# A change to a kernel

A Trainium2 kernel in raw Bass. Each change is traced through the code before it is run; then its result is given, and at the end why.

## The inputs

From the reference program:

~~~python
kernel_name = 'mk_vit_tower_cls_d2_tok_img768_r4_0fd8e4'
~~~

The reference program's inputs, by name, type and shape:

~~~text
x: float32 [128, 3, 64, 64]
cls_tok: float32 [1, 1, 192]
L0_tok_W: float32 [192, 768]
L0_tok_b: float32 [192]
L0_attn_w_qkv: float32 [192, 2304]
L0_attn_scale: float32 [12]
L0_attn_w_out: float32 [768, 192]
L0_attn_b_out: float32 [192]
L0_ffn_w_in: float32 [1024, 192]
L0_ffn_g_in: float32 [192]
L0_ffn_w_out: float32 [192, 512]
L0_ffn_g_out: float32 [512]
L1_attn_Wqkv: float32 [192, 576]
L1_attn_bqkv: float32 [576]
L1_attn_Wb1: float32 [192, 128]
L1_attn_Wb2: float32 [128, 60]
L1_attn_temperature: float32 [1]
L1_attn_Wproj: float32 [192, 192]
L1_attn_bproj: float32 [192]
L1_attn_ln_w: float32 [192]
L1_attn_ln_b: float32 [192]
L1_attn_mn_w: float32 [16]
L1_attn_mn_b: float32 [16]
L1_ffn_W1: float32 [128, 192]
L1_ffn_b1: float32 [128]
L1_ffn_W2: float32 [192, 128]
L1_ffn_b2: float32 [192]
L1_ffn_Wo: float32 [192, 192]
L1_ffn_bo: float32 [192]
L1_ffn_gamma: float32 [192]
L1_ffn_beta: float32 [192]
~~~

## The kernel

This version passes the check below. Parts that the changes do not touch are left out, as marked.

~~~python
from contextlib import ExitStack
import numpy as np
import concourse.bass as bass
from concourse import mybir
F32 = mybir.dt.float32
BF16 = mybir.dt.bfloat16
ALU = mybir.AluOpType
ACT = mybir.ActivationFunctionType
X = mybir.AxisListType.X
IMAGES, CHANNELS, SIDE = 128, 3, 64
PATCH = 16
GRID = SIDE // PATCH
TOKENS = GRID * GRID + 1
EMBED = 192
PER = 7
ROWS = PER * TOKENS
GROUPS = -(-IMAGES // PER)
LAST_IMAGE = IMAGES - PER
STRIPS = PER * CHANNELS * GRID
CHUNKS = CHANNELS * PATCH * PATCH // 128
HALF = EMBED // 2
HEADS = 12
HEAD0 = 64
INNER = HEADS * HEAD0
QTILES = INNER // 128
KEEP = int(TOKENS * 0.75)
DROP = TOKENS - 1 - KEEP
HIDDEN0 = 512
HEAD1 = EMBED // HEADS
HIDDEN1 = 128
GATES = 5
SINE_ORDER = 6
STAGES = 5
STEPS = GROUPS + STAGES - 1
BIG = float(2.0 ** 100)
FILLER = -float(2.0 ** 110)
ROUND = 1.5 * 2.0 ** 23
EPS = 1e-5
EPS_RMS = 1e-6
EPS_QUANT = 1e-5
EPS_DEN = 1e-6
C_IDENT, C_SCORE, C_BLOCK, C_CAUSAL, C_KIND, C_PARITY = 0, 128, 256, 384, 512, 640
C_WIDTH = 642
def constant_table():
    t = np.zeros((128, C_WIDTH), np.float32)
    image = np.arange(ROWS) // TOKENS
    same = image[:, None] == image[None, :]
    t[:, C_IDENT:C_IDENT + 128] = np.eye(128)
    t[:ROWS, C_SCORE:C_SCORE + ROWS] = np.where(same, np.where(np.eye(ROWS, dtype=bool), BIG, 0.0), -BIG)
# ... lines 50 to 52 left out
    t[1, C_KIND:C_KIND + ROWS] = np.arange(ROWS) % TOKENS == 0
    t[:, C_PARITY] = np.arange(128) % 32 < HEAD1
    t[:, C_PARITY + 1] = np.arange(128) % 32 >= HEAD1
    return t
def sine_coefficients():
    w = np.sqrt((np.cos(np.pi * (np.arange(64) + 0.5) / 64) + 1) / 2)
    c = np.polyfit(w * w, np.sqrt(2) * np.sin(np.pi * w) / (2 * w), SINE_ORDER)
    return [float(x / 4.0 ** (SINE_ORDER - n)) for n, x in enumerate(c)]
def build(nc, a, table, out):
    ctx = ExitStack()
    with ctx:
        def sb(name, shape, dt=F32):
            return ctx.enter_context(nc.sbuf_tensor(name, shape, dt))
        def sem(name):
            return ctx.enter_context(nc.semaphore(name))
        consts = sb("consts", [128, C_WIDTH])
        ident = consts[:, C_IDENT:C_IDENT + 128]
        block_mask = consts[0:ROWS, C_BLOCK:C_BLOCK + ROWS]
        causal_mask = consts[0:ROWS, C_CAUSAL:C_CAUSAL + ROWS]
# ... lines 72 to 134 left out
        ROWLEN = TOKENS + 8 - DROP - 1
# ... lines 136 to 189 left out
        relu_qk = sb("relu_qk", [HALF, 4, ROWS])
        feat_qk = sb("feat_qk", [HALF, 4, ROWS])
        feat_k = sb("feat_k", [HALF, 2, 2, ROWS])
        tanh_hid = sb("tanh_hid", [HIDDEN1, ROWS])
        hidT = sb("hidT", [HIDDEN1, ROWS])
        tanh_par = sb("tanh_par", [ROWS, HEADS, GATES])
        wave = sb("wave", [ROWS, HEADS])
        wave_sq = sb("wave_sq", [ROWS, HEADS])
        poly = sb("poly", [ROWS, 2, HEADS])
        amp = sb("amp", [ROWS, 2, HEADS])
        amps = sb("amps", [ROWS, HEADS])
        sine = sb("sine", [ROWS, HEADS])
        sine_sq = sb("sine_sq", [ROWS, HEADS])
        cosine = sb("cosine", [ROWS, HEADS])
        overlap = sb("overlap", [ROWS, HEADS])
        tanh_over = sb("tanh_over", [ROWS, HEADS])
        tanh_int = sb("tanh_int", [ROWS, HEADS])
        v_raw = sb("v_raw", [ROWS, HEADS, HEAD1])
        v1 = sb("v1", [ROWS, HEADS, HEAD1 + 1])
        weightsT = sb("weightsT", [ROWS, HEADS, ROWS])
        den = sb("den", [ROWS, HEADS])
        den_inv = sb("den_inv", [ROWS, HEADS])
        ratio = sb("ratio", [ROWS, HEADS, HEAD1])
        ratio_sum = sb("ratio_sum", [ROWS, HEADS])
        centred = sb("centred", [ROWS, HEADS, HEAD1])
        centred_sq = sb("centred_sq", [ROWS, HEADS, HEAD1])
        sq_sum = sb("sq_sum", [ROWS, HEADS])
        spread_h = sb("spread_h", [ROWS, HEADS])
        rstd_h = sb("rstd_h", [ROWS, HEADS])
        att1 = sb("att1", [ROWS, HEADS, HEAD1])
        att1T = sb("att1T", [HALF + 1, 2, ROWS])
        h3 = sb("h3", [ROWS, 2, EMBED])
        stats3 = sb("stats3", [ROWS, 6])
        moments3 = sb("moments3", [ROWS, 2])
        spread3 = sb("spread3", [ROWS, 1])
        rstd3 = sb("rstd3", [ROWS, 1])
        norm3 = sb("norm3", [ROWS, EMBED])
        norm3T = sb("norm3T", [HALF + 1, 2, ROWS])
        hid1T = sb("hid1T", [HIDDEN1, ROWS])
# ... lines 229 to 238 left out
        pad = sb("pad", [128, 1])
        bank = {n: [ctx.enter_context(nc.psum_tensor(f"bank_{n}{i}", [128, 512], F32)) for i in range(2)]
                for n in ("embed", "att", "ffn", "lin")}
        E0, E1 = bank["embed"]
        A0, A1 = bank["att"]
        M0, M1 = bank["ffn"]
        L0, L1 = bank["lin"]
        step_names = """
            strips_cut patches0 patches1 patchT0 patchT1 embedded h0_copied h0_biased stats0 moments0 spread0 rstd0
            norm0 norm0_turned norm0T v_half0 v_half1 v_copied0 v_copied1
            qk_done0 qk_done1 qk_done2 qk_copied0 qk_copied1 qk_copied2
            dots01 dots23 packed0 packed1 packed2 packed3 shifted expd probs
            widened0 widened1 widened2 turned0 turned1 turned2 probsT0 probsT1 probsT2 att_done0 att_done1 att_copied0 att_copied1
            proj0 h1
            moments1 rstd1 unit_in half_c2 big_in int_in in_turned in_copied gate_done up_done tanh_gate
            product scaled square_sum mean_square rms_inv big_out int_out out_turned out_copied down_done h2
            stats2 moments2 rstd2 norms2 norms_turned norms_copied qk1 hid relu_qk feat_q feat_k_all feat_k
            tanh_hid hidT params tanh_par overlap tanh_over tanh_int v1
            a_done01 a_done2 a_masked0 a_masked1 a_masked2 num centred centred_sq sq_sum rstd_h
            att1 att1_turned att1_copied proj1 h3
            moments3 rstd3 norm3 norm3_turned norm3_copied hid1 hid1_copied h3_beta out4 out4_copied
            moments4 rstd4 scaled4 result
        """.split()
        S = {n: sem("s_" + n) for n in step_names}
        RUN = {n: sem("run_" + n) for n in "v_att v_in v_out v_lin v_last p_ffn p_lin p_gate p_head p_last".split()}
        strips_in = [sem("strips_in0"), sem("strips_in1")]
        stored = [sem("stored0"), sem("stored1")]
        ld_const, ld_tok, ld_qkv, ld_ffn, ld_lin, ld_late = (sem("ld_" + n) for n in
                                                            ("const", "tok", "qkv", "ffn", "lin", "late"))
        setup_pe, setup_turned, setup_dve, setup_sums, setup_ternary, setup_act, setup_pool, setup_row = (
            sem("setup_" + n) for n in ("pe", "turned", "dve", "sums", "ternary", "act", "pool", "row"))
        ready = sem("ready")
        READY = 2
        block = ctx.enter_context(nc.Block())
        def after(eng, semaphore, count):
            if not isinstance(count, int) or count > 0:
                eng.wait_ge(semaphore, count)
        def chain_of(eng, semaphore, links):
            count = [0]
            def then(g, instruction):
                count[0] = count[0] % links + 1
                instruction.then_inc(semaphore, 1)
                eng.wait_ge(semaphore, g * links + count[0])
            return then
        def iterations(eng, run):
            first = STAGES - 1 + (STAGES - 1) % 2
            end = first + (GROUPS - first) // 2 * 2
            for i in range(first):
                run(i, i % 2, [0 <= i - n < GROUPS for n in range(STAGES)])
            with eng.Fori(0, (end - first) // 2) as pair:
                run(2 * pair + first, 0, [True] * STAGES)
                run(2 * pair + (first + 1), 1, [True] * STAGES)
            for i in range(end, STEPS):
                run(i, i % 2, [0 <= i - n < GROUPS for n in range(STAGES)])
        def in_turn(i, parity, active, steps):
            for stage, step in steps:
                if active[stage]:
                    step(i - stage, (parity + stage) % 2)
        def row(ap):
            return ap.rearrange("(o n) -> o n", o=1)
        def parts(tile, n):
            return tile[:, 0:n * ROWS].rearrange("p (n r) -> p n r", n=n)
        @block.sync
        def _(sp):
            all_strips = a["x"].rearrange("b c (y r) w -> (b c y) (r w)", r=PATCH)
            def load(semaphore, dst, src):
                sp.dma_start(dst, src).then_inc(semaphore, 16)
            def load_column(semaphore, dst, src):
                sp.dma_start(dst, src, allow_slow_non_contiguous=True).then_inc(semaphore, 16)
            def load_strips(g, p):
                after(sp, S["strips_cut"], g - 1)
                first = g * PER if not isinstance(g, int) else min(g * PER, LAST_IMAGE)
                sp.dma_start(strips[:, p].rearrange("s r w -> s (r w)"),
                             all_strips[bass.ds(first * CHANNELS * GRID, STRIPS), :]).then_inc(strips_in[p], 16)
            load(ld_const, consts[:, :], table)
            load(ld_tok, w_tok_raw[:, :, :], a["L0_tok_W"].rearrange("(k p) n -> p k n", k=2))
# ... lines 315 to 329 left out
            load(ld_lin, b_p1[:, :], row(a["L1_attn_bproj"]))
            for h in range(HALF // HEAD1):
                load_column(ld_lin, mn_wb[h * HEAD1:(h + 1) * HEAD1, 0:1], a["L1_attn_mn_w"].rearrange("(n o) -> n o", o=1))
                load_column(ld_lin, mn_wb[h * HEAD1:(h + 1) * HEAD1, 1:2], a["L1_attn_mn_b"].rearrange("(n o) -> n o", o=1))
            load(ld_lin, w1_raw[:, :], a["L1_ffn_W1"])
            load(ld_lin, w2_raw[:, :, :], a["L1_ffn_W2"].rearrange("(k p) n -> p k n", k=2))
# ... lines 336 to 350 left out
            for g in range(2, 4):
                load_strips(g, g % 2)
            with sp.Fori(2, GROUPS // 2) as pair:
                load_strips(2 * pair, 0)
                load_strips(2 * pair + 1, 1)
            load_strips(GROUPS - 1, (GROUPS - 1) % 2)
        @block.gpsimd
        def _(pool):
# ... lines 359 to 363 left out
            eps_ln, eps_rms = gain_eps[0:ROWS, 6:7], gain_eps[0:ROWS, 7:8]
            pool.memset(eps_head[:, :], HEAD1 * EPS)
            for n, c in enumerate(sine_coefficients()):
                pool.memset(sine_terms[:, n, :], c)
            pool.memset(pad_pool[:, :], 0.0)
            pool.memset(patchT[:, :, :], 0.0)
            pool.memset(scores[:, :, :], FILLER)
            pool.memset(v1[:, :, :], 1.0)
            pool.memset(norms2T[:, :, :], 1.0)
            pool.memset(att1T[:, :, :], 1.0)
# ... lines 374 to 381 left out
            def rstd(g, chain, rstd_ready, var, spread, rstd_out, eps):
                chain(g, pool.tensor_tensor(spread, var, eps, ALU.add))
                pool.tensor_tensor(rstd_out, spread, minus_half[0:ROWS, 0:spread.shape[1]], ALU.pow) \
                    .then_inc(rstd_ready, 1)
            def p_strips(g, p):
                pool.wait_ge(strips_in[p], 16 * (g // 2 + 1) if isinstance(g, int) else 8 * (g - p) + 16)
                after(pool, S["patches1"], g)
                pool.tensor_tensor(pad_pool[:, :], pad_pool[:, :], ones[:, 0:1], ALU.mult)
                pool.tensor_copy(patches[:, :, :].rearrange("p x (r c) -> p x r c", r=PATCH),
                                 strips[:, p].rearrange("p r (x c) -> p x r c", x=GRID)).then_inc(S["strips_cut"], 1)
            def p_rstd0(g, p):
                pool.wait_ge(S["moments0"], g + 1)
                rstd(g, chain_of(pool, S["spread0"], 1), S["rstd0"], moments0[:, 1:2], spread0[:, :], rstd0[:, :], eps_ln)
            def p_h0(g, p):
                pool.wait_ge(S["norm0"], g + 1)
                pool.tensor_tensor(h0[:, p], h0[:, p], b_o0[:, :], ALU.add).then_inc(S["h0_biased"], 1)
            def p_rstd1(g, p):
                pool.wait_ge(S["moments1"], g + 1)
                in_chain(g, pool.tensor_tensor(spread1[:, 0:1], moments1[:, 1:2], gain1, ALU.mult))
                rstd(g, in_chain, S["rstd1"], spread1[:, 0:1], spread1[:, 1:2], rstd1[:, :], eps1)
            def p_rms(g, p):
                pool.wait_ge(S["square_sum"], g + 1)
                rstd(g, chain_of(pool, S["mean_square"], 1), S["rms_inv"], square_sum[:, :], mean_square[:, :], rms_inv[:, :], eps_rms)
            def p_scaled(g, p):
                pool.wait_ge(S["product"], g + 1)
                pool.tensor_tensor(scaled[:, :], product[:, :], g_out[:, :], ALU.mult).then_inc(S["scaled"], 1)
            def p_rstd2(g, p):
                pool.wait_ge(S["moments2"], g + 1)
                norms_chain(g, pool.tensor_tensor(spread2[:, 0], moments2[:, 1:2].to_broadcast([ROWS, 2]), gain2, ALU.mult))
                rstd(g, norms_chain, S["rstd2"], spread2[:, 0], spread2[:, 1], rstd2[:, :], eps2)
            def p_feat_k(g, p):
                pool.wait_ge(S["feat_k_all"], g + 1)
                for odd in range(2):
                    keep = consts[0:HALF, C_PARITY + odd:C_PARITY + odd + 1].unsqueeze(2).to_broadcast([HALF, 2, ROWS])
                    last = pool.tensor_tensor(feat_k[:, odd], feat_qk[:, 2:4, :], keep, ALU.mult)
                last.then_inc(S["feat_k"], 1)
# ... lines 418 to 433 left out
            def p_centred_sq(g, p):
                pool.wait_ge(S["centred"], g + 1)
                pool.tensor_tensor(centred_sq[:, :, :], centred[:, :, :], centred[:, :, :], ALU.mult) \
                    .then_inc(S["centred_sq"], 1)
            def p_rstd_h(g, p):
                pool.wait_ge(S["sq_sum"], g + 1)
                rstd(g, chain_of(pool, RUN["p_head"], 1), S["rstd_h"], sq_sum[:, :], spread_h[:, :], rstd_h[:, :], eps_head[0:ROWS, :])
            def p_rstd3(g, p):
                pool.wait_ge(S["moments3"], g + 1)
                rstd(g, last_chain, S["rstd3"], moments3[:, 1:2], spread3[:, :], rstd3[:, :], eps_ln)
            def p_h3_beta(g, p):
                pool.wait_ge(S["h3"], g + 1)
                pool.tensor_tensor(h3_beta[:, :], h3[:, p], beta[:, :], ALU.add).then_inc(S["h3_beta"], 1)
            def p_rstd4(g, p):
                pool.wait_ge(S["moments4"], g + 1)
                rstd(g, last_chain, S["rstd4"], moments4[:, 1:2], spread4[:, :], rstd4[:, :], eps_ln)
# ... lines 450 to 454 left out
        def _(dve):
            done = [0]
            def link(instruction):
                done[0] += 1
                instruction.then_inc(setup_dve, 1)
                dve.wait_ge(setup_dve, done[0])
# ... lines 461 to 517 left out
            def stats(g, chain, stats_tile, moments, moments_ready, src):
                chain(g, dve.bn_stats(stats_tile[:, :], src))
                dve.memset(pad[0:ROWS, :], 0.0)
                dve.bn_aggr(moments[:, :], stats_tile[:, :]).then_inc(moments_ready, 1)
            def v_h0(g, p):
                dve.wait_ge(S["embedded"], g + 1)
                dve.tensor_tensor(h0[:, p], E0[0:ROWS, 0:EMBED], start[:, :], ALU.add).then_inc(S["h0_copied"], 1)
            def v_stats0(g, p):
                dve.wait_ge(S["h0_copied"], g + 1)
                stats(g, chain_of(dve, S["stats0"], 1), stats0, moments0, S["moments0"], h0[:, p])
            def v_norm0(g, p):
                dve.wait_ge(S["rstd0"], g + 1)
                after(dve, S["norm0_turned"], g)
                dve.tensor_scalar(norm0[:, :], h0[:, p], moments0[:, 0:1], rstd0[:, 0:1],
                                  ALU.subtract, ALU.mult).then_inc(S["norm0"], 1)
            def v_pack(f, src):
                def step(g, p):
                    dve.wait_ge(dots[f // 2], g + 1)
                    place = QTILES * (f % 2) + 3 * (f // 2)
                    dve.tensor_reduce(scores[:, place:place + 3, TOKENS - 1::-1],
                                      src[0:ROWS, 0:3 * ROWS].rearrange("p (h b j) -> p h j b", h=3, b=PER),
                                      X, ALU.max).then_inc(packed[f], 1)
# ... lines 540 to 548 left out
            def v_drop(g, p):
                dve.memset(pad[0:ROWS, :], 0.0)
                for h in range(HEADS):
                    last = dve.match_replace(kept[:, h, :], top[:, h, :], scores[:, h, :], BIG)
                att_chain(g, last)
# ... lines 554 to 561 left out
            def v_probs(g, p):
                dve.wait_ge(S["expd"], g + 1)
                att_chain(g, dve.tensor_reduce(exp_sum[:, :], expd[:, :, :], X, ALU.add))
                att_chain(g, dve.reciprocal(exp_inv[:, :], exp_sum[:, :]))
                dve.tensor_tensor(probs[:, :, :], expd[:, :, ::-1],
                                  exp_inv[:, :].unsqueeze(2).to_broadcast([ROWS, HEADS, TOKENS]),
                                  ALU.mult).then_inc(S["probs"], 1)
            def masked(turned, mask, dst, ready_sem, src):
                def step(g, p):
                    dve.wait_ge(turned, g + 1)
                    dve.tensor_tensor(dst, parts(src, 4)[0:ROWS], mask.unsqueeze(1).to_broadcast([ROWS, 4, ROWS]),
                                      ALU.mult).then_inc(ready_sem, 1)
                return step
# ... lines 575 to 584 left out
            def v_h1(g, p):
                dve.wait_ge(S["h0_biased"], g + 1)
                dve.wait_ge(S["proj0"], g + 1)
                dve.tensor_tensor(h1[:, p], A1[0:ROWS, 0:EMBED], h0[:, p], ALU.add).then_inc(S["h1"], 1)
            def v_u_in(g, p):
# ... lines 590 to 592 left out
                in_chain(g, dve.scalar_tensor_tensor(u_in[:, :], h1[:, p], moments1[:, 0:1], g_in[:, :],
                                                      ALU.subtract, ALU.mult))
                in_chain(g, dve.tensor_reduce(umax_in[:, :], u_in[:, :], X, ALU.max, apply_absolute_value=True))
            def v_big_in(g, p):
                dve.wait_ge(S["rstd1"], g + 1)
# ... lines 598 to 608 left out
            def v_gated(g, p):
                dve.wait_ge(S["tanh_gate"], g + 1)
                out_chain(g, dve.scalar_tensor_tensor(gated[:, :], tanh_gate[:, :], 1.0, M1[0:ROWS, :], ALU.add, ALU.mult))
                dve.wait_ge(S["up_done"], g + 1)
                dve.tensor_tensor(product[:, :], M0[0:ROWS, :], gated[:, :], ALU.mult).then_inc(S["product"], 1)
            def v_big_out(g, p):
                dve.wait_ge(S["scaled"], g + 1)
                out_chain(g, dve.tensor_reduce(umax_out[:, :], scaled[:, :], X, ALU.max, apply_absolute_value=True))
                dve.wait_ge(S["rms_inv"], g + 1)
                out_chain(g, dve.tensor_scalar(row_gain[:, :], rms_inv[:, :], half_c2[:, 0:1], None, ALU.mult))
# ... lines 619 to 624 left out
            def v_h2(g, p):
                dve.wait_ge(S["down_done"], g + 1)
                dve.scalar_tensor_tensor(h2[:, p], M0[0:ROWS, 0:EMBED], unit_out[:, 0:1], h1[:, p],
                                         ALU.mult, ALU.add).then_inc(S["h2"], 1)
            def v_stats2(g, p):
                dve.wait_ge(S["h2"], g + 1)
                stats(g, chain_of(dve, S["stats2"], 1), stats2, moments2, S["moments2"], h2[:, p])
            def v_norms2(g, p):
                dve.wait_ge(S["rstd2"], g + 1)
                for n in range(2):
                    last = dve.tensor_scalar(norms2[:, n], h2[:, p], moments2[:, 0:1], rstd2[:, n:n + 1],
                                             ALU.subtract, ALU.mult)
                last.then_inc(S["norms2"], 1)
            def v_hidT(g, p):
                dve.wait_ge(S["tanh_hid"], g + 1)
                dve.scalar_tensor_tensor(hidT[:, :], tanh_hid[:, :], 1.0, L0[:, 0:ROWS], ALU.add, ALU.mult) \
                    .then_inc(S["hidT"], 1)
            def v_feat(g, p):
                dve.wait_ge(S["relu_qk"], g + 1)
                for n, ready_sem in ((2, S["feat_k_all"]), (0, S["feat_q"])):
                    dve.scalar_tensor_tensor(feat_qk[:, n:n + 2, :], exp_qk[:, n:n + 2, :], 1.0, relu_qk[:, n:n + 2, :],
                                             ALU.min, ALU.add).then_inc(ready_sem, 1)
            def v_v1(g, p):
                dve.wait_ge(S["tanh_int"], g + 1)
                dve.scalar_tensor_tensor(v1[:, :, 0:HEAD1], tanh_int[:, :].unsqueeze(2).to_broadcast([ROWS, HEADS, HEAD1]), 3.0,
                                         v_raw[:, :, :], ALU.add, ALU.mult).then_inc(S["v1"], 1)
            def v_ratio(g, p):
                num = L0[0:ROWS, 0:HEADS * (HEAD1 + 1)].rearrange("p (h d) -> p h d", h=HEADS)
                dve.wait_ge(S["num"], g + 1)
                lin_chain(g, dve.tensor_scalar(den[:, :], num[:, :, HEAD1], 2.0, 2 * EPS_DEN, ALU.mult, ALU.add))
                lin_chain(g, dve.reciprocal(den_inv[:, :], den[:, :]))
                lin_chain(g, dve.tensor_tensor(ratio[:, :, :], num[:, :, 0:HEAD1],
                                               den_inv[:, :].unsqueeze(2).to_broadcast([ROWS, HEADS, HEAD1]), ALU.mult))
                lin_chain(g, dve.tensor_reduce(ratio_sum[:, :], ratio[:, :, :], X, ALU.add))
                dve.scalar_tensor_tensor(centred[:, :, :], ratio_sum[:, :].unsqueeze(2).to_broadcast([ROWS, HEADS, HEAD1]),
                                         -1.0 / HEAD1, ratio[:, :, :], ALU.mult, ALU.add).then_inc(S["centred"], 1)
            def v_sq_sum(g, p):
                dve.wait_ge(S["centred_sq"], g + 1)
                dve.tensor_reduce(sq_sum[:, :], centred_sq[:, :, :], X, ALU.add).then_inc(S["sq_sum"], 1)
            def v_att1(g, p):
                dve.wait_ge(S["rstd_h"], g + 1)
                dve.tensor_tensor(att1[:, :, :], centred[:, :, :],
                                  rstd_h[:, :].unsqueeze(2).to_broadcast([ROWS, HEADS, HEAD1]), ALU.mult) \
                    .then_inc(S["att1"], 1)
            def v_h3(g, p):
                dve.wait_ge(S["proj1"], g + 1)
                dve.tensor_tensor(h3[:, p], L0[0:ROWS, 256:256 + EMBED], h2[:, p], ALU.add).then_inc(S["h3"], 1)
            def v_stats3(g, p):
                dve.wait_ge(S["h3"], g + 1)
                stats(g, last_chain, stats3, moments3, S["moments3"], h3[:, p])
            def v_norm3(g, p):
                dve.wait_ge(S["rstd3"], g + 1)
                dve.tensor_scalar(norm3[:, :], h3[:, p], moments3[:, 0:1], rstd3[:, 0:1],
                                  ALU.subtract, ALU.mult).then_inc(S["norm3"], 1)
# ... lines 679 to 694 left out
            packed = [S["packed0"], S["packed1"], S["packed2"], S["packed3"]]
            v_causal = [masked(t, causal_mask, weightsT[:, 4 * f:4 * f + 4, :], m, src) for f, (t, m, src) in enumerate(
                ((S["a_done01"], S["a_masked0"], L1), (S["a_done01"], S["a_masked1"], L0), (S["a_done2"], S["a_masked2"], L1)))]
            iterations(dve, lambda i, parity, active: in_turn(i, parity, active, [
                (4, v_stats3), (3, v_stats2), (4, v_norm3), (3, v_norms2),
# ... lines 700 to 706 left out
        def _(act):
            copied = [0]
            def evac(dst, src, turned):
                act.wait_ge(setup_turned, turned)
                act.copy(dst, src).then_inc(setup_act, 1)
                copied[0] += 1
            for k in range(0, CHUNKS, 2):
                evac(w_tok[:, k:k + 2, :], (E0 if k % 4 == 0 else E1)[:, 0:2 * EMBED].rearrange("p (k n) -> p k n", k=2), k // 2 + 1)
            evac(w1[0:HALF, :, :], L0[0:HALF, 0:2 * HIDDEN1].rearrange("p (k n) -> p k n", k=2), 4)
            evac(wo[:, :, :], L1[0:HALF, 0:2 * EMBED].rearrange("p (k n) -> p k n", k=2), 5)
            for n in range(4):
# ... lines 718 to 725 left out
            act.wait_ge(ready, READY)
            def copy_step(waits, dst, src, done_sem):
                def step(g, p):
                    for w in waits:
                        act.wait_ge(w, g + 1)
                    act.copy(dst, src).then_inc(done_sem, 1)
                return step
# ... lines 733 to 741 left out
            def a_norm0T(g, p):
                act.wait_ge(S["norm0_turned"], g + 1)
                act.copy(norm0T[:, :, :], parts(E1, 2)[0:HALF]).then_inc(S["norm0T"], 1)
            def a_v(n):
                def step(g, p):
                    act.wait_ge((S["v_half0"], S["v_half1"])[n], g + 1)
                    if n == 0:
                        after(act, S["att_done1"], g - 1)
                    act.copy(v0[:, p, n * 384:(n + 1) * 384], (E0, E1)[n][0:ROWS, 0:384]) \
                        .then_inc((S["v_copied0"], S["v_copied1"])[n], 1)
                return step
            def a_qk(n):
                def step(g, p):
                    act.wait_ge((S["qk_done0"], S["qk_done1"], S["qk_done2"])[n], g + 1)
                    if n == 0:
                        after(act, S["dots23"], g - 1)
                    act.copy(qkT[:, p, 4 * n:4 * n + 4, :], parts((E0, E1, E0)[n], 4)) \
                        .then_inc((S["qk_copied0"], S["qk_copied1"], S["qk_copied2"])[n], 1)
                return step
            def a_exp(g, p):
                act.wait_ge(S["shifted"], g + 1)
                act.activation(expd[:, :, :], shifted[:, :, :], ACT.Exp, scale=-1.0).then_inc(S["expd"], 1)
            a_probsT = [copy_step([(S["turned0"], S["turned1"], S["turned2"])[f]], probsT[:, 4 * f:4 * f + 4, :],
                                  parts((A0, A1, A0)[f], 4)[0:ROWS], (S["probsT0"], S["probsT1"], S["probsT2"])[f]) for f in range(3)]
            a_att = [copy_step([(S["att_done0"], S["att_done1"])[n]], att0T[:, 3 * n:3 * n + 3, :], parts((A1, A0)[n], 3),
                               (S["att_copied0"], S["att_copied1"])[n]) for n in range(2)]
            def a_int_in(g, p):
                act.wait_ge(S["big_in"], g + 1)
                act.activation(int_in[:, :], big_in[:, :], ACT.Copy, bias=-ROUND).then_inc(S["int_in"], 1)
            a_in_T = copy_step([S["in_turned"]], int_inT[:, :, :],
                               M0[:, :].bitcast(BF16)[0:HALF, 0:256].rearrange("p (k n) -> p k n", k=2)[:, :, 0:ROWS],
                               S["in_copied"])
            def a_tanh_gate(g, p):
                act.wait_ge(S["gate_done"], g + 1)
                act.wait_ge(S["unit_in"], g + 1)
                act.activation(tanh_gate[:, :], M1[0:ROWS, :], ACT.Tanh, scale=unit_in[:, 0:1]).then_inc(S["tanh_gate"], 1)
            def a_square(g, p):
                act.wait_ge(S["product"], g + 1)
                act.wait_ge(S["half_c2"], g + 1)
                act.activation(squares[:, :], product[:, :], ACT.Square, scale=half_c2[:, 1:2],
                               accum_out=square_sum[:, :]).then_inc(S["square_sum"], 1)
            def a_int_out(g, p):
                act.wait_ge(S["big_out"], g + 1)
                act.activation(int_out[:, :], big_out[:, :], ACT.Copy, bias=-ROUND).then_inc(S["int_out"], 1)
            a_out_T = copy_step([S["out_turned"]], int_outT[:, :, :],
                                M1[:, :].bitcast(BF16)[:, 0:512].rearrange("p (k n) -> p k n", k=4)[:, :, 0:ROWS],
                                S["out_copied"])
            a_norms_T = copy_step([S["norms_turned"]], norms2T[0:HALF, :, :], parts(L0, 4)[0:HALF], S["norms_copied"])
            def a_qk1(g, p):
                act.wait_ge(S["qk1"], g + 1)
                act.activation(exp_qk[:, :, :], parts(L1, 4)[0:HALF], ACT.Exp)
                act.activation(relu_qk[:, :, :], parts(L1, 4)[0:HALF], ACT.Relu).then_inc(S["relu_qk"], 1)
            def a_tanh_hid(g, p):
                act.wait_ge(S["hid"], g + 1)
                act.activation(tanh_hid[:, :], L0[:, 0:ROWS], ACT.Tanh, scale=0.5)
                act.copy(v_raw[:, :, :], L0[0:ROWS, 128:128 + EMBED].rearrange("p (h d) -> p h d", h=HEADS)) \
                    .then_inc(S["tanh_hid"], 1)
            def a_tanh_par(g, p):
                act.wait_ge(S["params"], g + 1)
                act.activation(tanh_par[:, :, :], L0[0:ROWS, 384:384 + HEADS * GATES].rearrange("p (h n) -> p h n", n=GATES),
                               ACT.Tanh).then_inc(S["tanh_par"], 1)
            def a_interference(g, p):
                act.wait_ge(S["overlap"], g + 1)
                act.activation(tanh_over[:, :], overlap[:, :], ACT.Tanh, scale=0.25).then_inc(S["tanh_over"], 1)
                act.wait_ge(S["tanh_over"], g + 1)
                act.activation(tanh_int[:, :], tanh_over[:, :], ACT.Tanh, scale=temp[:, 0:1]).then_inc(S["tanh_int"], 1)
            a_att1_T = copy_step([S["att1_turned"]], att1T[0:HALF, :, :], parts(L1, 2)[0:HALF], S["att1_copied"])
            a_norm3_T = copy_step([S["norm3_turned"]], norm3T[0:HALF, :, :], parts(M1, 2)[0:HALF], S["norm3_copied"])
            def a_hid1(g, p):
                act.wait_ge(S["hid1"], g + 1)
                act.activation(hid1T[:, :], M0[:, 0:ROWS], ACT.Relu).then_inc(S["hid1_copied"], 1)
            def a_store(g, p):
                act.wait_ge(S["result"], g + 1)
                if isinstance(g, int) and g == GROUPS - 1:
                    first = (GROUPS - 1) * PER
                    n = (IMAGES - first) * TOKENS
                    act.dma_start(out[first * TOKENS:IMAGES * TOKENS, :], result[ROWS - n:ROWS, p]).then_inc(stored[p], 16)
                else:
                    act.dma_start(out[bass.ds(g * ROWS, ROWS), :], result[:, p]).then_inc(stored[p], 16)
            iterations(act, lambda i, parity, active: in_turn(i, parity, active, [
                (0, a_patchT(0, E0, S["patches0"], S["patchT0"])), (0, a_patchT(1, E1, S["patches1"], S["patchT1"])),
                (4, a_norm3_T), (3, a_norms_T), (4, a_hid1), (3, a_tanh_hid), (3, a_qk1),
                (0, a_norm0T), (3, a_tanh_par), (0, a_v(0)), (0, a_v(1)), (4, a_store), (3, a_interference), (1, a_exp),
                (0, a_qk(0)), (2, a_int_in), (2, a_in_T), (0, a_qk(1)), (2, a_tanh_gate), (0, a_qk(2)),
                (1, a_probsT[0]), (1, a_probsT[1]), (1, a_probsT[2]), (2, a_square), (1, a_att[0]), (1, a_att[1]),
                (2, a_int_out), (2, a_out_T), (3, a_att1_T),
            ]))
            act.wait_ge(stored[0], 16 * ((GROUPS + 1) // 2))
            act.wait_ge(stored[1], 16 * (GROUPS // 2))
        @block.tensor
        def _(pe):
            def turn(dst, src, identity):
                return pe.transpose(dst, src, identity)
            pe.wait_ge(ld_const, 16)
            pe.wait_ge(ld_tok, 48)
            for k in range(0, CHUNKS, 2):
                if k == 4:
                    pe.wait_ge(setup_act, 1)
                for j in range(2):
                    for e in range(2):
                        last = turn((E0 if k % 4 == 0 else E1)[:, j * EMBED + e * HALF:j * EMBED + (e + 1) * HALF],
                                    w_tok_raw[:, e, (k + j) * 128:(k + j + 1) * 128], ident[0:HALF, 0:HALF])
                last.then_inc(setup_turned, 1)
            pe.wait_ge(ld_lin, 16 * 25)
            for k in range(2):
                last = turn(L0[0:HALF, k * HIDDEN1:(k + 1) * HIDDEN1], w1_raw[:, k * HALF:(k + 1) * HALF], ident)
            last.then_inc(setup_turned, 1)
            for k in range(2):
                for e in range(2):
                    last = turn(L1[0:HALF, k * EMBED + e * HALF:k * EMBED + (e + 1) * HALF],
                                wo_raw[:, e, k * HALF:(k + 1) * HALF], ident[0:HALF, 0:HALF])
            last.then_inc(setup_turned, 1)
            pe.wait_ge(setup_pool, 1)
            pe.wait_ge(setup_sums, 1)
            pe.matmul(M0[:, 0:2], ones[:, :], abs_sums[:, :], start=True, stop=True).then_inc(setup_pe, 1)
            pe.wait_ge(setup_ternary, 1)
            for n in range(4):
                if n >= 2:
                    pe.wait_ge(setup_act, 3 + 2 + n - 1)
                for k in range(2):
                    for j in range(2):
                        last = turn((A0, A1)[n % 2][:, :].bitcast(BF16)[0:HALF, k * 256 + j * 128:k * 256 + (j + 1) * 128],
                                    w_in_q[:, 2 * n + j, k * HALF:(k + 1) * HALF], ident_b[:, :])
                last.then_inc(setup_turned, 1)
            for n in range(2):
                pe.wait_ge(setup_act, 3 + 2 + 3 + n)
                for k in range(2):
                    for e in range(2):
                        last = turn((A0, A1)[n % 2][:, :].bitcast(BF16)[:, k * EMBED + e * HALF:k * EMBED + (e + 1) * HALF],
                                    w_out_q[:, e, (2 * n + k) * 128:(2 * n + k + 1) * 128], ident_b[0:HALF, 0:HALF])
                last.then_inc(setup_turned, 1)
            pe.wait_ge(setup_act, 3 + 2)
            for bank_tile, c0, c1 in ((L0, 0, 384), (L1, 384, 576)):
                for k in range(2):
                    pe.matmul(bank_tile[0:1, 0:c1 - c0], ln_wb[:, k, 1:2], w_qkv1_raw[:, k, c0:c1], start=k == 0, stop=k == 1)
# ... lines 877 to 884 left out
            last.then_inc(setup_pe, 1)
            pe.matmul(M1[0:ROWS, 0:EMBED], token_kind, start_rows[:, :], start=True, stop=True)
            pe.wait_ge(setup_row, 3)
            pe.matmul(M1[0:ROWS, EMBED:2 * EMBED], ones[0:1, 0:ROWS], b2o_row[:, :], start=True, stop=True) \
                .then_inc(setup_pe, 1)
            pe.wait_ge(ready, READY)
            pe.wait_ge(ld_qkv, 32)
            pe.wait_ge(ld_late, 16 * 10)
            def t_patches(n, bank_tile, freed, done_sem):
                def step(g, p):
                    pe.wait_ge(S["strips_cut"], g + 1)
                    after(pe, freed, g)
                    dst = bank_tile[:, 0:STRIPS * GRID].rearrange("p (s x) -> p s x", x=GRID)
                    for x in range(GRID):
                        last = turn(dst[:, :, x], patches[:, x, 128 * n:128 * (n + 1)], ident[0:STRIPS, 0:STRIPS])
                    last.then_inc(done_sem, 1)
                return step
            def t_embed(g, p):
                pe.wait_ge(S["patchT0"], g + 1)
                pe.wait_ge(S["patchT1"], g + 1)
                for k in range(CHUNKS):
                    last = pe.matmul(E0[0:ROWS, 0:EMBED], patchT[:, k, :], w_tok[:, k, :], start=k == 0, stop=k == CHUNKS - 1)
                last.then_inc(S["embedded"], 1)
            def t_norm0(g, p):
                pe.wait_ge(S["norm0"], g + 1)
                for k in range(2):
                    last = turn(parts(E1, 2)[0:HALF, k], norm0[:, k * HALF:(k + 1) * HALF], ident[0:ROWS, 0:ROWS])
                last.then_inc(S["norm0_turned"], 1)
            def t_v(n):
                def step(g, p):
                    pe.wait_ge(S["norm0T"], g + 1)
                    if n == 0:
                        pe.wait_ge(S["h0_copied"], g + 1)
                    for k in range(2):
                        last = pe.matmul((E0, E1)[n][0:ROWS, 0:384], norm0T[:, k, :],
                                         w_qkv0[:, k, 2 * INNER + n * 384:2 * INNER + (n + 1) * 384], start=k == 0, stop=k == 1)
                    last.then_inc((S["v_half0"], S["v_half1"])[n], 1)
                return step
            def t_qk(n):
                def step(g, p):
                    pe.wait_ge((S["v_copied0"], S["v_copied1"], S["qk_copied0"])[n], g + 1)
                    for j in range(4):
                        for k in range(2):
                            tile = 4 * n + j
                            last = pe.matmul(parts((E0, E1, E0)[n], 4)[:, j], w_qkv0[:, k, tile * 128:(tile + 1) * 128],
                                             norm0T[:, k, :], start=k == 0, stop=k == 1)
                    last.then_inc((S["qk_done0"], S["qk_done1"], S["qk_done2"])[n], 1)
                return step
            def t_dots(n):
                def step(g, p):
                    if n == 0:
                        pe.wait_ge(S["qk_copied2"], g + 1)
                        after(pe, S["att_copied1"], g)
                        after(pe, S["h1"], g)
                    else:
                        pe.wait_ge(S["packed0"], g + 1)
                        pe.wait_ge(S["packed1"], g + 1)
                    dst = [parts(A0, 3)[0:ROWS], parts(A1, 3)[0:ROWS]]
                    for odd in range(2):
                        pe.matmul(dst[odd], ident_b[0:ROWS, 0:ROWS],
                                  score_mask_b[:, :].unsqueeze(1).to_broadcast([ROWS, 3, ROWS]),
                                  start=True, stop=False, skip_group_check=True)
                    for j in range(3):
                        for odd in range(2):
                            r, tile = HEAD0 * odd, 3 * n + j
                            last = pe.matmul(dst[odd][:, j], qkT[r:r + HEAD0, p, tile, :],
                                             qkT[r:r + HEAD0, p, QTILES + tile, :],
                                             start=False, stop=j == 2, skip_group_check=True)
                    last.then_inc((S["dots01"], S["dots23"])[n], 1)
                return step
            def t_probs(f):
                def step(g, p):
                    pe.wait_ge((S["widened0"], S["widened1"], S["widened2"])[f], g + 1)
                    if f == 2:
                        pe.wait_ge(S["probsT0"], g + 1)
                    for j in range(4):
                        last = turn(parts((A0, A1, A0)[f], 4)[0:ROWS, j], wide[:, 4 * f + j].rearrange("p b j -> p (b j)"),
                                    ident[0:ROWS, 0:ROWS])
                    last.then_inc((S["turned0"], S["turned1"], S["turned2"])[f], 1)
                return step
            def t_att0(n):
                def step(g, p):
                    pe.wait_ge(S["probsT2"], g + 1)
                    if n == 0:
                        pe.wait_ge(S["v_copied1"], g + 1)
                    dst = parts((A1, A0)[n], 3)
                    for j in range(3):
                        for odd in range(2):
                            tile = 3 * n + j
                            head = 2 * tile + odd
                            last = pe.matmul(dst[64 * odd:64 * odd + 64, j], v0[:, p, head * HEAD0:(head + 1) * HEAD0],
                                             probsT[:, QTILES * odd + tile, :], start=True, stop=True)
                    last.then_inc((S["att_done0"], S["att_done1"])[n], 1)
                return step
# ... lines 979 to 985 left out
            def t_int_in(g, p):
# ... lines 987 to 989 left out
                for k in range(2):
                    last = turn(M0[:, :].bitcast(BF16)[0:HALF, k * 128:k * 128 + ROWS],
                                int_in[:, k * HALF:(k + 1) * HALF], ident_b[0:ROWS, 0:ROWS])
                last.then_inc(S["in_turned"], 1)
# ... lines 994 to 1002 left out
            def t_int_out(g, p):
                pe.wait_ge(S["int_out"], g + 1)
                for k in range(4):
                    last = turn(M1[:, :].bitcast(BF16)[:, k * 128:k * 128 + ROWS],
                                int_out[:, k * 128:(k + 1) * 128], ident_b[0:ROWS, 0:ROWS])
                last.then_inc(S["out_turned"], 1)
            def t_down(g, p):
                pe.wait_ge(S["out_copied"], g + 1)
                for k in range(4):
                    last = pe.matmul(M0[0:ROWS, 0:EMBED], int_outT[:, k, :], w_out[:, k, :], start=k == 0, stop=k == 3)
                last.then_inc(S["down_done"], 1)
            def t_norms2(g, p):
                pe.wait_ge(S["norms2"], g + 1)
                after(pe, S["h3"], g)
                for n in range(2):
                    for k in range(2):
                        last = turn(parts(L0, 4)[0:HALF, 2 * n + k], norms2[:, n, k * HALF:(k + 1) * HALF],
                                    ident[0:ROWS, 0:ROWS])
                last.then_inc(S["norms_turned"], 1)
            def t_lin_in(g, p):
                pe.wait_ge(S["norms_copied"], g + 1)
                for k in range(2):
                    rows = HALF + 1 - k
                    pe.matmul(L0[0:ROWS, 128:128 + EMBED], norms2T[0:rows, 2 + k, :],
                              w_qkv1[0:rows, k, 2 * EMBED:3 * EMBED], start=k == 0, stop=k == 1)
                for k in range(2):
                    last = pe.matmul(L0[:, 0:ROWS], w_g1[:, k, :], norms2T[0:HALF, k, :], start=k == 0, stop=k == 1)
                last.then_inc(S["hid"], 1)
                for j in range(4):
                    for k in range(2):
                        rows = HALF + 1 - k
                        last = pe.matmul(parts(L1, 4)[0:HALF, j], w_qkv1[0:rows, k, j * HALF:(j + 1) * HALF],
                                         norms2T[0:rows, 2 + k, :], start=k == 0, stop=k == 1)
                last.then_inc(S["qk1"], 1)
            def t_params(g, p):
                pe.wait_ge(S["hidT"], g + 1)
                pe.matmul(L0[0:ROWS, 384:384 + HEADS * GATES], hidT[:, :], w_g2[:, :, :].rearrange("p h n -> p (h n)"),
                          start=True, stop=True).then_inc(S["params"], 1)
            def t_lin(quadrants, done_sem):
                def step(g, p):
                    if 0 in quadrants:
                        pe.wait_ge(S["feat_q"], g + 1)
                        pe.wait_ge(S["feat_k"], g + 1)
                        pe.wait_ge(S["tanh_par"], g + 1)
                    else:
                        pe.wait_ge(S["a_masked0"], g + 1)
                    for t in range(2):
                        for odd in range(2):
                            for q in quadrants:
                                last = pe.matmul(parts((L1, L0, L1)[q], 4)[0:ROWS, 2 * t + odd],
                                                 feat_k[32 * q:32 * q + 32, odd, t, :], feat_qk[32 * q:32 * q + 32, t, :],
                                                 start=True, stop=True)
                    last.then_inc(done_sem, 1)
                return step
            def t_num(g, p):
                pe.wait_ge(S["a_masked1"], g + 1)
                pe.wait_ge(S["a_masked2"], g + 1)
                pe.wait_ge(S["a_masked0"], g + 1)
                pe.wait_ge(S["v1"], g + 1)
                for q in range(3):
                    for t in range(2):
                        for odd in range(2):
                            head = 6 * t + 2 * q + odd
                            last = pe.matmul(L0[0:ROWS, head * (HEAD1 + 1):(head + 1) * (HEAD1 + 1)],
                                             weightsT[:, 4 * q + 2 * t + odd, :], v1[:, head, :], start=True, stop=True)
                last.then_inc(S["num"], 1)
            def t_att1(g, p):
                pe.wait_ge(S["att1"], g + 1)
                flat = att1[:, :, :].rearrange("p h d -> p (h d)")
                for k in range(2):
                    last = turn(parts(L1, 2)[0:HALF, k], flat[:, k * HALF:(k + 1) * HALF], ident[0:ROWS, 0:ROWS])
                last.then_inc(S["att1_turned"], 1)
            def t_proj1(g, p):
                pe.wait_ge(S["att1_copied"], g + 1)
                for k in range(2):
                    rows = HALF + 1 - k
                    last = pe.matmul(L0[0:ROWS, 256:256 + EMBED], att1T[0:rows, k, :], w_p1[0:rows, k, :],
                                     start=k == 0, stop=k == 1)
                last.then_inc(S["proj1"], 1)
            def of_stage2(count):
                return min(count, GROUPS) if isinstance(count, int) else count
            def t_norm3(g, p):
                pe.wait_ge(S["norm3"], g + 1)
                after(pe, S["out4_copied"], g)
                pe.wait_ge(S["out_copied"], of_stage2(g + 2))
                for k in range(2):
                    last = turn(parts(M1, 2)[0:HALF, k], norm3[:, k * HALF:(k + 1) * HALF], ident[0:ROWS, 0:ROWS])
                last.then_inc(S["norm3_turned"], 1)
            def t_hid1(g, p):
                pe.wait_ge(S["norm3_copied"], g + 1)
                pe.wait_ge(S["h2"], of_stage2(g + 2))
                for k in range(2):
                    rows = HALF + 1 - k
                    last = pe.matmul(M0[:, 0:ROWS], w1[0:rows, k, :], norm3T[0:rows, k, :], start=k == 0, stop=k == 1)
                last.then_inc(S["hid1"], 1)
            def t_out4(g, p):
                pe.wait_ge(S["hid1_copied"], g + 1)
                pe.matmul(M1[0:ROWS, 0:EMBED], hid1T[:, :], w2o[:, :], start=True, stop=True).then_inc(S["out4"], 1)
            iterations(pe, lambda i, parity, active: in_turn(i, parity, active, [
                (1, t_dots(0)), (0, t_patches(0, E0, S["qk_copied2"], S["patches0"])),
                (0, t_patches(1, E1, S["qk_copied1"], S["patches1"])), (4, t_norm3), (3, t_norms2), (1, t_dots(1)),
                (0, t_embed), (4, t_hid1), (3, t_lin_in), (4, t_out4), (0, t_norm0), (3, t_params),
                (0, t_v(0)), (0, t_v(1)), (0, t_qk(0)), (3, t_lin((0, 1), S["a_done01"])), (2, t_int_in), (0, t_qk(1)), (2, t_gate),
                (0, t_qk(2)), (1, t_probs(0)), (1, t_probs(1)), (3, t_lin((2,), S["a_done2"])), (1, t_probs(2)), (3, t_num),
                (1, t_att0(0)), (1, t_att0(1)), (2, t_int_out), (3, t_att1), (1, t_proj0), (2, t_down), (3, t_proj1),
            ]))
def kernel(**inputs):
    import concourse.bacc as bacc
    from concourse.bass_utils import run_bass_kernel_spmd
    nc = bacc.Bacc("TRN2", target_bir_lowering=False, num_devices=1)
    arrays, handles = {}, {}
    for name, value in inputs.items():
        arrays[name] = np.ascontiguousarray(value)
        handles[name] = nc.dram_tensor(name, arrays[name].shape, F32, kind="ExternalInput").ap()
    arrays["constants"] = constant_table()
    table = nc.dram_tensor("constants", arrays["constants"].shape, F32, kind="ExternalInput").ap()
    out = nc.dram_tensor("out", (IMAGES, TOKENS, EMBED), F32, kind="ExternalOutput").ap()
    build(nc, handles, table, out.rearrange("b t n -> (b t) n"))
    return run_bass_kernel_spmd(nc, [arrays], core_ids=[0]).results[0]["out"]
~~~

## The check

Each version is built for the chip and then run in the instruction-level simulator with its race detector on. The run must end, and the outputs must be finite and agree with the reference within bounds. A version can fail by a data race, a semaphore race, a deadlock, NaN or inf, wrong values, a read of memory that it has not written, or a refusal by the build. The simulator fills memory that was never written with NaN and refuses most reads of bytes that still belong to an earlier tile. The race detector takes semaphore waits and drains, with what follows from them, as order. Queue order serves between TensorE's matmuls and transposes, except in the row-tile case below; on another engine it does not order a compute instruction's write after an earlier compute instruction's read, whatever the distance. It also counts as data races, when nothing orders them, two engines on one PSUM bank and 32-partition quadrant, reads included; two matmuls from different row tiles of one tiling mode into one bank and quadrant; and two Pool instructions in which different Q7 cores both read or both write the same 16 partitions, the cores being counted from each operand's start partition. A wait on an engine's compute instruction covers its earlier compute instructions. Most reads of SBUF or PSUM bytes last written under another tensor's name are refused, padding included.

## Change 1, to the kernel above

~~~diff
--- before.py
+++ after.py
@@ -28,6 +28,8 @@
 HIDDEN0 = 512
 HEAD1 = EMBED // HEADS
 HIDDEN1 = 128
+SLOT = 32
+NUM_TILES = HEADS * SLOT // 128
 GATES = 5
 SINE_ORDER = 6
 STAGES = 5
@@ -205,8 +207,9 @@
         tanh_over = sb("tanh_over", [ROWS, HEADS])
         tanh_int = sb("tanh_int", [ROWS, HEADS])
         v_raw = sb("v_raw", [ROWS, HEADS, HEAD1])
-        v1 = sb("v1", [ROWS, HEADS, HEAD1 + 1])
+        v1 = sb("v1", [ROWS, HEADS, SLOT])
         weightsT = sb("weightsT", [ROWS, HEADS, ROWS])
+        numT = sb("numT", [128, NUM_TILES, ROWS])
         den = sb("den", [ROWS, HEADS])
         den_inv = sb("den_inv", [ROWS, HEADS])
         ratio = sb("ratio", [ROWS, HEADS, HEAD1])
@@ -254,7 +257,7 @@
             product scaled square_sum mean_square rms_inv big_out int_out out_turned out_copied down_done h2
             stats2 moments2 rstd2 norms2 norms_turned norms_copied qk1 hid relu_qk feat_q feat_k_all feat_k
             tanh_hid hidT params tanh_par overlap tanh_over tanh_int v1
-            a_done01 a_done2 a_masked0 a_masked1 a_masked2 num centred centred_sq sq_sum rstd_h
+            a_done01 a_done2 a_masked0 a_masked1 a_masked2 num_done num_copied num centred centred_sq sq_sum rstd_h
             att1 att1_turned att1_copied proj1 h3
             moments3 rstd3 norm3 norm3_turned norm3_copied hid1 hid1_copied h3_beta out4 out4_copied
             moments4 rstd4 scaled4 result
@@ -281,14 +284,7 @@
                 eng.wait_ge(semaphore, g * links + count[0])
             return then
         def iterations(eng, run):
-            first = STAGES - 1 + (STAGES - 1) % 2
-            end = first + (GROUPS - first) // 2 * 2
-            for i in range(first):
-                run(i, i % 2, [0 <= i - n < GROUPS for n in range(STAGES)])
-            with eng.Fori(0, (end - first) // 2) as pair:
-                run(2 * pair + first, 0, [True] * STAGES)
-                run(2 * pair + (first + 1), 1, [True] * STAGES)
-            for i in range(end, STEPS):
+            for i in range(STEPS):
                 run(i, i % 2, [0 <= i - n < GROUPS for n in range(STAGES)])
         def in_turn(i, parity, active, steps):
             for stage, step in steps:
@@ -649,7 +645,7 @@
                 dve.scalar_tensor_tensor(v1[:, :, 0:HEAD1], tanh_int[:, :].unsqueeze(2).to_broadcast([ROWS, HEADS, HEAD1]), 3.0,
                                          v_raw[:, :, :], ALU.add, ALU.mult).then_inc(S["v1"], 1)
             def v_ratio(g, p):
-                num = L0[0:ROWS, 0:HEADS * (HEAD1 + 1)].rearrange("p (h d) -> p h d", h=HEADS)
+                num = L0[0:ROWS, 0:HEADS * SLOT].rearrange("p (h d) -> p h d", h=HEADS)
                 dve.wait_ge(S["num"], g + 1)
                 lin_chain(g, dve.tensor_scalar(den[:, :], num[:, :, HEAD1], 2.0, 2 * EPS_DEN, ALU.mult, ALU.add))
                 lin_chain(g, dve.reciprocal(den_inv[:, :], den[:, :]))
@@ -805,6 +801,7 @@
                 act.activation(tanh_over[:, :], overlap[:, :], ACT.Tanh, scale=0.25).then_inc(S["tanh_over"], 1)
                 act.wait_ge(S["tanh_over"], g + 1)
                 act.activation(tanh_int[:, :], tanh_over[:, :], ACT.Tanh, scale=temp[:, 0:1]).then_inc(S["tanh_int"], 1)
+            a_num_T = copy_step([S["num_done"]], numT[:, :, :], parts(L0, NUM_TILES), S["num_copied"])
             a_att1_T = copy_step([S["att1_turned"]], att1T[0:HALF, :, :], parts(L1, 2)[0:HALF], S["att1_copied"])
             a_norm3_T = copy_step([S["norm3_turned"]], norm3T[0:HALF, :, :], parts(M1, 2)[0:HALF], S["norm3_copied"])
             def a_hid1(g, p):
@@ -824,7 +821,7 @@
                 (0, a_norm0T), (3, a_tanh_par), (0, a_v(0)), (0, a_v(1)), (4, a_store), (3, a_interference), (1, a_exp),
                 (0, a_qk(0)), (2, a_int_in), (2, a_in_T), (0, a_qk(1)), (2, a_tanh_gate), (0, a_qk(2)),
                 (1, a_probsT[0]), (1, a_probsT[1]), (1, a_probsT[2]), (2, a_square), (1, a_att[0]), (1, a_att[1]),
-                (2, a_int_out), (2, a_out_T), (3, a_att1_T),
+                (2, a_int_out), (2, a_out_T), (3, a_num_T), (3, a_att1_T),
             ]))
             act.wait_ge(stored[0], 16 * ((GROUPS + 1) // 2))
             act.wait_ge(stored[1], 16 * (GROUPS // 2))
@@ -1059,12 +1056,17 @@
                 pe.wait_ge(S["a_masked2"], g + 1)
                 pe.wait_ge(S["a_masked0"], g + 1)
                 pe.wait_ge(S["v1"], g + 1)
-                for q in range(3):
-                    for t in range(2):
-                        for odd in range(2):
-                            head = 6 * t + 2 * q + odd
-                            last = pe.matmul(L0[0:ROWS, head * (HEAD1 + 1):(head + 1) * (HEAD1 + 1)],
-                                             weightsT[:, 4 * q + 2 * t + odd, :], v1[:, head, :], start=True, stop=True)
+                for n in range(NUM_TILES):
+                    for c in range(128 // SLOT):
+                        head = 128 // SLOT * n + c
+                        t, q, odd = head // 6, head % 6 // 2, head % 2
+                        last = pe.matmul(parts(L0, NUM_TILES)[SLOT * c:SLOT * (c + 1), n], v1[:, head, :],
+                                         weightsT[:, 4 * q + 2 * t + odd, :], start=True, stop=True)
+                last.then_inc(S["num_done"], 1)
+            def t_num_turn(g, p):
+                pe.wait_ge(S["num_copied"], g + 1)
+                for n in range(NUM_TILES):
+                    last = turn(L0[0:ROWS, 128 * n:128 * (n + 1)], numT[:, n, :], ident)
                 last.then_inc(S["num"], 1)
             def t_att1(g, p):
                 pe.wait_ge(S["att1"], g + 1)
@@ -1103,7 +1105,7 @@
                 (0, t_patches(1, E1, S["qk_copied1"], S["patches1"])), (4, t_norm3), (3, t_norms2), (1, t_dots(1)),
                 (0, t_embed), (4, t_hid1), (3, t_lin_in), (4, t_out4), (0, t_norm0), (3, t_params),
                 (0, t_v(0)), (0, t_v(1)), (0, t_qk(0)), (3, t_lin((0, 1), S["a_done01"])), (2, t_int_in), (0, t_qk(1)), (2, t_gate),
-                (0, t_qk(2)), (1, t_probs(0)), (1, t_probs(1)), (3, t_lin((2,), S["a_done2"])), (1, t_probs(2)), (3, t_num),
+                (0, t_qk(2)), (1, t_probs(0)), (1, t_probs(1)), (3, t_lin((2,), S["a_done2"])), (1, t_probs(2)), (3, t_num), (3, t_num_turn),
                 (1, t_att0(0)), (1, t_att0(1)), (2, t_int_out), (3, t_att1), (1, t_proj0), (2, t_down), (3, t_proj1),
             ]))
 def kernel(**inputs):
~~~

### Trace

1. The diff, hunk by hunk.
   - Constants: `SLOT = 32`, `NUM_TILES = HEADS * SLOT // 128` = 384 // 128 = 3.
   - SBUF: `v1` goes from [119, 12, 17] to [119, 12, 32]; `numT` [128, 3, 119] is new.
   - Semaphores: `num_done` and `num_copied` are new.
   - `iterations`: the `Fori` is gone and all STEPS trips are unrolled for every engine that uses it.
   - `v_ratio`: `num` views L0[0:119, 0:384] with a pitch of 32 per head.
   - ACT: `a_num_T` copies L0 to `numT`. It sits in the turn list after `(2, a_out_T)` and before `(3, a_att1_T)`.
   - PE: `t_num` writes L0 transposed, in column tiles, and raises `num_done`. The new `t_num_turn` waits on `num_copied`, turns back into L0 and raises `num`.
   - PE list: `(3, t_num_turn)` comes directly after `(3, t_num)` and before `(1, t_att0(0))`.

2. Constants. PER = 7, TOKENS = 17, ROWS = 119, GROUPS = ceil(128/7) = 19, STAGES = 5, STEPS = 23. The old `first` was 4 and `end` was 4 + 15 // 2 * 2 = 18, so trips 0 to 3 were already unrolled. The new loop gives 0 to 22 with int `i` and the same `i % 2`. `p_strips` takes its int branch, 16 * (g // 2 + 1), the int form of its dynamic branch. `load_strips` keeps its own `Fori` on SP and does not use `iterations`. Every printed helper has an int branch, so this hunk closes.

3. Space and semaphores. `v1` grows from 816 to 1536 bytes and `numT` adds 3 * 119 * 4 = 1428, so growth is 2148 bytes per partition. The total cannot be formed because many `sb` lines are left out. `step_names` now holds 122 names, with 10 in RUN, 4 in `strips_in` and `stored`, 6 loads, 8 setup and `ready`. That makes 151, below the 256 on the core, of which some are reserved.

4. Are the new `v1` columns 17 to 31 written before PE reads them? `pool.memset(v1[:, :, :], 1.0)` covers the whole tile, and `v_v1` rewrites only columns 0:16. Column 16 stays 1.0, as the denominator needs. Columns 17 to 31 hold finite ones.

5. The arithmetic of `t_num`. The stationary operand is `v1[:, head, :]` [119, 32] and the moving one is `weightsT[...]` [119, 119]. The output is [32, 119] at `parts(L0, 3)[32c:32c+32, n]`.
   - n=0, c=0: head 0, t=0, q=0, odd=0, weights slot 0.
   - n=1, c=2: head 6, t=1, q=0, odd=0, slot 2.
   - n=2, c=3: head 11, t=1, q=2, odd=1, slot 8+2+1 = 11.
   
   The old head was 6t + 2q + odd, which gives 0, 6 and 11 for the same slots. The product is the old one transposed. Output starts at 0, 32, 64 and 96 are the legal column tile positions in the Trainium skill's account of TensorE. K is 119 in each, so all of them start at row 0 and no different row tiles meet here.

6. The turn back. The source `numT[:, n, :]` is [128, 119], the identity is [128, 128], and the destination is L0[0:119, 128n:128n+128]. Column 128n + 32c + d is head 4n + c, element d. `v_ratio` reads at head * 32 + d, the same place. Columns reach 384 of 512, inside one bank. All 128 partitions of `numT` are written by the ACT copy of L0, where four column tiles filled 0 to 127. Layout and values close.

7. Does the wider L0 range clash with neighbours? `t_params` writes 384:444, and `t_lin` waits on `tanh_par` before `t_num` comes up, so that read is over. `t_proj1` writes 256:448, which now overlaps 256:384 of `num`. It waits on `att1_copied`, which follows `att1_turned`, `att1`, `rstd_h`, `sq_sum`, `centred_sq` and `centred`. `centred` follows the `lin_chain` waits on the instructions that read `num`. That overlap is ordered.

8. Is the L0 bank free of other engines at `t_num`? It waits on `a_masked1`, the DVE read of L0, on both other masks, and on `v1`. `a_tanh_hid`'s reads come before `v_hidT` and `t_params`. `a_num_T` waits on `num_done`, and the turns wait on `num_copied`. Data order around the bank holds, provided the waits can be met.

9. Can they be met? PE's list around the change reads `(1, t_probs(2)), (3, t_num), (3, t_num_turn), (1, t_att0(0)), (1, t_att0(1))`. ACT's list reads `(2, a_square), (1, a_att[0]), (1, a_att[1]), (2, a_int_out), (2, a_out_T), (3, a_num_T), (3, a_att1_T)`. Each engine carries out its waits in its own program order. The question is whether anything ahead of `a_num_T` on ACT needs PE work placed behind `t_num_turn`.

10. Trips by hand.
    - i=0: only stage 0 is active, so neither step runs.
    - i=1: stage 1 with g=0. PE runs `t_att0(0)` and `att_done0` becomes 1; ACT's `a_att[0]` waits for 1. Stage 3 is inactive.
    - i=2: stage 1 with g=1, `att_done0` becomes 2, and stage 3 is still inactive.
    - i=3: active is [True, True, True, True, False]. Stage 3 has g=0, stage 1 has g=2, stage 2 has g=1.
    
    At i=3 PE issues `t_num` (`num_done` = 1) and then reaches `pe.wait_ge(S["num_copied"], g + 1)`, which is `num_copied` >= 1. The only increment of `num_copied` is in `a_num_T`. ACT at i=3 must first pass `a_att[0]`, whose `copy_step` waits `att_done0` >= 3. The count is 2, and its third increment is in `t_att0(0)` of i=3, behind PE's blocked wait.

11. Could ACT still get to `a_num_T` another way? `in_turn` emits the list strictly in order, and `act.wait_ge(w, g + 1)` stands before the copy. `att_done0` is raised in `t_att0` alone, once per group. ACT also needs `att_done1` >= 3 for `a_att[1]`, from `t_att0(1)`, again behind the PE wait. `a_out_T` needs `out_turned` >= 2, raised by `t_int_out`, which is later in PE's list as well. The cycle is therefore closed three times over. PE waits on ACT's `num_copied`, and ACT waits on PE's `att_done0`.

12. Does the old code show the same pattern for stage 3? There `t_num` was followed by `t_att0`, and `num` went to DVE with no ACT step in between. `a_att1_T` answers `t_att1`, whose next dependant `t_proj1` lies after the `t_att0` pair, so ACT could serve it in time. The new round trip through ACT is what lies across the `t_att0` pair.

13. Weighing. Layout, shapes, initialised bytes and bank order all close on printed lines. The circular wait at i=3 depends on no timing and comes on the first trip where the new code runs; no fault of another kind was found ahead of it. The left-out lines hold other steps and cannot raise `num_copied`, because its name appears only in the added lines. The forecast is that PE and ACT stop for ever at trip 3.

Verdict before the run: it deadlocks (chance of passing: 2 in 100).

### Result

The version deadlocked.

~~~text
DeadlockException: Deadlock detected!
simulate(): machine quiescent with 28 timeline(s) still parked — deadlock:
  core 0 I-10630: parked on SemWait { wait: SyncWait { sync_type: semaphore, id: 100, ant_name: Some("s_strips_cut"), wait_mode: sem_ge_reg, wait_value: None, wait_reg: Some("SP_tmp_110") }, receive_overhead_ns: 0 }
  core 0 I-2195: parked on SemWait { wait: SyncWait { sync_type: semaphore, id: 198, ant_name: Some("s_num"), wait_mode: sem_ge_imm, wait_value: Some(1), wait_reg: None }, receive_overhead_ns: 7 }
  core 0 I-278: parked on SemWait { wait: SyncWait { sync_type: semaphore, id: 160, ant_name: Some("s_product"), wait_mode: sem_ge_imm, wait_value: Some(2), wait_reg: None }, receive_overhead_ns: 35 }
[cut]
~~~

## Trying a fix

Steps 10 and 11 found the cycle. In the cut message, `s_num` at 1 is `v_ratio` for g=0; `s_product` at 2 is g=1, wanted by `a_square` and `p_scaled`. DVE likely reaches `v_gated` only after `v_ratio`, so `a_num_T` must precede `a_square` too, not just `a_att[0]`.

~~~diff
--- before.py
+++ after.py
@@ -821,6 +821,6 @@
                 (0, a_norm0T), (3, a_tanh_par), (0, a_v(0)), (0, a_v(1)), (4, a_store), (3, a_interference), (1, a_exp),
                 (0, a_qk(0)), (2, a_int_in), (2, a_in_T), (0, a_qk(1)), (2, a_tanh_gate), (0, a_qk(2)),
-                (1, a_probsT[0]), (1, a_probsT[1]), (1, a_probsT[2]), (2, a_square), (1, a_att[0]), (1, a_att[1]),
-                (2, a_int_out), (2, a_out_T), (3, a_num_T), (3, a_att1_T),
+                (1, a_probsT[0]), (1, a_probsT[1]), (1, a_probsT[2]), (3, a_num_T), (2, a_square), (1, a_att[0]), (1, a_att[1]),
+                (2, a_int_out), (2, a_out_T), (3, a_att1_T),
             ]))
             act.wait_ge(stored[0], 16 * ((GROUPS + 1) // 2))
~~~

ACT now meets `a_num_T` right after `a_probsT[2]`, as PE meets `t_num` right after `t_probs(2)`. PE can then turn, raise `num` and go on to `t_att0`, and DVE can pass `v_ratio`. Rewriting `numT` is safe: `num_done` of the next group follows the earlier turns on PE. The risk is a race or an order in left-out DVE lines that the deadlock hid; the printed waits make that unlikely. Chance of passing: 88 in 100.

The patched version passed the check.

The run confirms that the build, the race detector and the values pass (simulator only, not run on a chip). The patch cures the fault and keeps the whole change; ACT now waits for `num_done` before `a_square`, which holds `a_square` back no further if, as the try guessed, DVE makes that `product` only after `v_ratio`. The order of DVE's list was a guess at left-out lines. Moving `t_num_turn` behind `t_int_out` would break the printed cycles, but not that likely one.

## Why change 1 failed

Each engine takes its waits in program order, as the in-order lists of `in_turn` and the deadlock report bear out. Before the change no ACT step stood between `t_num` and `v_ratio`, so `t_att0` stood behind no copy that ACT makes after `a_att[0]` in the same trip. A chip would be harmed too: the Trainium skill's page on hangs names an unsatisfiable set of semaphore waits as a cause (not run).

The trace in hindsight. The forecast was right, and steps 9 to 11 decided it. The recount gives 122 step names and 151 semaphores, growth of 2148 bytes, and a count of 2 against a wait for 3, as the trace has them. The trace did miss a link: it went past `a_square`, which comes before `a_att[0]`, and by the message `product` never reached 2, so ACT stopped no later than there, ahead of the `att_done0` wait at which step 11 has it. The DVE half of that cycle needs left-out lines. The patched version keeps the layout, turns and unrolled loop unchanged, so its pass settles the doubts of steps 2 to 8 for the simulator.

To carry over. When a software-pipelined kernel gains a TensorE to ACT to TensorE round trip, list every ACT step placed before the new copy and check that none waits, directly or through another engine, on work issued behind TensorE's new wait.
